# A change to a kernel

A Trainium2 kernel in raw Bass. Each change is traced through the code before it is run; then its result is given, and at the end why.

## The inputs

From the reference program:

~~~python
kernel_name = 'mk_gnn_preln_d1_gnn_r32_9c816e'
~~~

The reference program's inputs, by name, type and shape:

~~~text
x: float32 [3125, 128]
src: int32 [103125]
dst: int32 [103125]
edge_attr_16: float32 [103125, 16]
L0_gnn_W1: float32 [5, 256, 256]
L0_gnn_B1: float32 [5, 256]
L0_gnn_BNW: float32 [5, 256]
L0_gnn_BNB: float32 [5, 256]
L0_gnn_W2: float32 [5, 128, 256]
L0_gnn_B2: float32 [5, 128]
L0_gnn_EW: float32 [5, 128, 16]
L0_gnn_EB: float32 [5, 128]
~~~

## The kernel

This version passes the check below. Parts that the changes do not touch are left out, as marked.

~~~python
import concourse.bass as bass
from concourse import mybir
from contextlib import ExitStack
P = 128
N_NODES, D = 3125, 128
N_EDGES, EDGE_F = 103125, 16
HID = 2 * D
LAYERS = 5
EPS = 1e-5
NODE_TILES = -(-N_NODES // P)
LAST_ROWS = N_NODES - (NODE_TILES - 1) * P
REC = 1 + EDGE_F
EXACT = 256
GW = 6
SG = 3
SC = SG * GW
COLS = 25 * 7 * SC
STRIPS = COLS // SC
GROUPS = COLS // GW
CHUNKS = 7
CW = COLS // CHUNKS
CSTRIPS = CW // SC
T = 2
WIN = T * P
STEP = 8
AW = NODE_TILES * GW
SLOTS = 2
CNT_BANKS = 3
FIRSTS = -(-N_EDGES // WIN) - 1
LIN = (FIRSTS + 1) * WIN
PAIRS = LIN + WIN
FAR = 1 << 20
GB = 106
BLOCKS = -(-GROUPS // GB)
ROW_TILES = 33
RUN = 11
TILES = ROW_TILES * NODE_TILES
STEPS = -(-(-(-N_EDGES // P)) // RUN)
DW = 40
LEAD = 2
ATTR_PARTS = ((0, 2), (2, 6), (6, 12), (12, 18), (18, 25))
SELF_TILE = TILES
BATCH = 5
PAD_TILES = TILES + NODE_TILES
BATCHES = PAD_TILES // BATCH
UNITS = -(-NODE_TILES // 4)
UW = 4 * P
TERMS = 6
SK = TERMS * REC
PIECES = 2
LN_SCALE = 1024.0
TOP = 2.0 ** 14
ALU = mybir.AluOpType
ACT = mybir.ActivationFunctionType
F32, BF16, FP16, I32 = mybir.dt.float32, mybir.dt.bfloat16, mybir.dt.float16, mybir.dt.int32
AX = mybir.AxisListType
W1A, W2T, B1, BNW, BNB, B2 = 0, 256, 512, 514, 516, 518
WP_COLS = 646
W1B, EWB = 0, 256
MP_COLS = 256 + SK
PLUS1, S_A, S_B, M_A, M_B, EPSC, ZERO, STACK = 0, 1, 2, 3, 4, 5, 6, 8
C_COLS = STACK + SK
ds = bass.ds
STAGE, DST_AT, TAB_AT, X_AT, ATTR_AT = 616, 1640, 1706, 1772, 2028
COUNT_AT, KEYS_AT, KEYS_OUT_AT = 0, 8, 9
MOMENTS_AT, SD_AT, SHIFT_AT, NORM_AT = 18, 24, 26, 27
AGG0_AT, AGG0_SPAN = 74, 100
class Steps:
    def __init__(self, engine, sem, base=0):
        self.engine, self.sem, self.base, self.n = engine, sem, base, 0
    def then(self, ins):
        self.n += 1
        ins.then_inc(self.sem, 1)
        self.engine.wait_ge(self.sem, self.base + self.n)
def window_of(i, q):
    return P * (i // 3) + 43 * (i % 3) + 4 * q - 17
def last_step(c):
    return max(i for i in range(STEPS) if window_of(i, 0) < (c + 1) * CW)
def step_strip(i):
    return max(i - LEAD, 0)
# ... lines 81 to 89 left out
def agg0_steps(u):
    n = CHUNKS * NODE_TILES - NODE_TILES
    return [(j // NODE_TILES, j % NODE_TILES) for j in range(n) if AGG0_AT + j * AGG0_SPAN // n == u]
def gin_program(nc, x, first, dst_lin, pair_lin, src, dst, attr, consts, wpack, mpack, out, rest_dram):
    assert COLS % CHUNKS == 0 and CW % SC == 0 and CHUNKS % 2 == 1 and UNITS % 2 == 1
    assert SG * AW <= 512 and PAD_TILES % BATCH == 0 and TILES * P >= N_EDGES and STEPS * RUN <= TILES
    with ExitStack() as whole:
        def sem(name):
            return whole.enter_context(nc.semaphore(name))
        def sb(ctx, name, shape, dt):
            return ctx.enter_context(nc.sbuf_tensor(name, shape, dt))
        banks = [whole.enter_context(nc.psum_tensor(f"bank{i}", [P, 512], F32)) for i in range(8)]
        adj_t = sb(whole, "adj", [P, NODE_TILES * COLS], BF16)
        adj = adj_t[:, :].rearrange("p (k c) -> p k c", k=NODE_TILES)
        hp_t = sb(whole, "h_pieces", [P, NODE_TILES * PIECES * D], FP16)
        hp = hp_t[:, :].rearrange("p (k s f) -> p k s f", k=NODE_TILES, s=PIECES)
        h1 = sb(whole, "h1", [P, 2, COLS], F32)
        agg0 = h1[:, 1, :]
        s6 = sb(whole, "edge_sums", [SK, COLS], BF16)
        cst = sb(whole, "const_rows", [P, C_COLS], F32)
        wp = sb(whole, "weights", [P, WP_COLS], F32)
        mp = h1[:, 0, COLS - MP_COLS:COLS]
        ident = sb(whole, "ident", [P, P], BF16)
        flag = sb(whole, "flag", [1, 1], I32)
        def units(view, u):
            return view[:, 4 * u:min(4 * u + 4, NODE_TILES)]
        def rest_view(c):
            return h1[:, 0, :].bitcast(BF16)[:, ds(c * (2 * CW), CW)]
        l_c = sem("consts_loaded")
        l_wp = sem("weights_loaded")
        l_mp = sem("edge_weights_loaded")
        hp_done = sem("h_pieces_done")
        with ExitStack() as ctx:
            key_a = sb(ctx, "key_a", [P, BLOCKS * GB, T, 2], BF16)
            tot = sb(ctx, "counted", [P, STRIPS], F32)
            iota_a = sb(ctx, "iota_a", [P, AW], BF16)
            iota_lo = sb(ctx, "iota_lo", [P, P], BF16)
# ... lines 127 to 138 left out
            def carver():
                cut = [0]
                def carve(n, dt=BF16):
                    a = cut[0]
                    cut[0] += n if dt == BF16 else 2 * n
                    assert cut[0] <= 2 * (COLS - MP_COLS)
                    v = h1_words[:, a:cut[0]]
                    return v if dt == BF16 else v.bitcast(dt)
                return carve
# ... lines 148 to 161 left out
            def row_st(b):
                return words[0:GB, 3 * b, s0:s0 + WIN]
            def hi_st(b):
                return words[0:GB, 3 * b, s0 + WIN:s0 + 2 * WIN]
            def pair_st(b):
                return words[0:GB, 3 * b + 1, s0:s0 + 2 * WIN]
            def rel_st(b):
                return wordsf[0:GB, 3 * b + 2, s0:s0 + WIN]
            def lo_st(b):
                return adj[0:GB, 3 * b + 2, STAGE + 2 * WIN:STAGE + 3 * WIN]
            def a_st(b):
                return adj[0:GB, 3 * b + 2, STAGE + 3 * WIN:STAGE + 4 * WIN]
            first_i = words[:, 3 * BLOCKS, s0:s0 + FIRSTS]
            def less_st(b):
                return wordsf[0:GB, 3 * BLOCKS + 1 + b, s0:s0 + FIRSTS]
# ... lines 177 to 215 left out
            s_mv = sem("ln_moments")
            s_sd = sem("ln_deviation")
            s_sh = sem("ln_shift_made")
            s_y = sem("ln_normalised")
            s_hi = sem("ln_high_piece")
            s_own = sem("own_edges_added")
            s_agg0 = sem("first_layer_chunk")
            s_agg0_ev = sem("first_layer_chunk_out")
            s_tot = sem("counted_reduced")
            s_all = sem("counted_summed")
            cnt_ps, att_ps, stack_ps, agg0_ps = banks[0:CNT_BANKS], banks[3:5], banks[5], banks[6:8]
            PIECES_OWN = diag_pieces()
            def out_view(u):
                return adj[:, :, ds(u * SC, SC)].rearrange("p k (g m) -> p g k m", g=SG)
            def bank_view(b):
                return cnt_ps[b][:, 0:SG * AW].rearrange("p (g k m) -> p g k m", g=SG, m=GW)
            def equal(out, values, key, n, j):
                pairs = values[:, 0:n].rearrange("p (c t) -> p c t", t=2)
                return nc.vector.tensor_tensor(out.rearrange("p (j c t) -> p j c t", j=j, t=2),
                                               pairs.unsqueeze(1).to_broadcast([P, j, n // 2, 2]),
                                               key.unsqueeze(2).to_broadcast([P, j, n // 2, 2]), ALU.is_equal)
            def agg0_products(k, c, bank, stop):
                for s in range(PIECES):
                    last = nc.tensor.matmul(bank[:, 0:CW], hp[:, k, s, :], adj[:, k, ds(c * CW, CW)],
                                            start=(k == 0 and s == 0), stop=stop and s == PIECES - 1)
                return last
            def stack(w):
                return nc.tensor.matmul(stack_ps[0:SK, 0:w], cst[0:REC, STACK:STACK + SK], sums[:, 0:w],
                                        start=True, stop=True, skip_group_check=True)
            def take_off(diag, w):
                return nc.tensor.matmul(stack_ps[0:SK, 0:w], diag[:, :], piece[:, 0:w], start=False, stop=True,
                                        skip_group_check=True)
            def stacked_out(out, w):
                return nc.scalar.activation(out, stack_ps[0:SK, 0:w], ACT.Identity, bias=cst[0:SK, PLUS1:PLUS1 + 1])
            with nc.Block() as block:
                @block.sync
                def _(sp):
                    sp.dma_start(first_i, first.partition_broadcast(P)).then_inc(s_first, 16)
                    sp.dma_start(cst[:, :], consts).then_inc(l_c, 16)
                    def attr_rows(m):
                        a, b = ATTR_PARTS[m]
                        sp.dma_start(attr_i[:, a:b, :],
                                     attr[:, a * ROW_TILES * REC:b * ROW_TILES * REC].rearrange(
                                         "p (k x) -> p k x", k=b - a)).then_inc(s_attr[m], 16)
                    sp.wait_ge(s_row[0], 16)
                    sp.dma_start(dst_st, dst[:, 0:TILES].rearrange("p (k t) -> p k t", k=NODE_TILES)).then_inc(s_dst, 16)
                    attr_rows(0)
                    sp.wait_ge(s_pair[0], 16)
                    for m in range(1, len(ATTR_PARTS)):
                        attr_rows(m)
                    sp.dma_start(wp[:, :], wpack[0]).then_inc(l_wp, 16)
                    sp.dma_start(mp, mpack[0]).then_inc(l_mp, 16)
                @block.gpsimd
                def _(pool):
                    nc.gpsimd.iota(thr[:, :], [[GW * GB, BLOCKS]], base=0, channel_multiplier=GW,
                                   allow_small_or_imprecise_dtypes=True).then_inc(s_thr, 1)
                    nc.gpsimd.memset(x_st[:, NODE_TILES - 1, :], 0.0).then_inc(s_zero, 1)
                    nc.gpsimd.memset(ident[:, :], 0.0).then_inc(s_ident0, 1)
                    nc.gpsimd.memset(ones[:, :], 1.0)
                    nc.gpsimd.iota(iota_a[:, :].rearrange("p (k m) -> p k m", m=GW), [[STEP, NODE_TILES], [1, GW]], base=0,
                                   channel_multiplier=0, allow_small_or_imprecise_dtypes=True)
                    nc.gpsimd.iota(iota_lo[:, :], [[1, P]], base=0, channel_multiplier=0,
                                   allow_small_or_imprecise_dtypes=True)
                    nc.gpsimd.iota(iota_d, [[1, DW]], base=0, channel_multiplier=0,
                                   allow_small_or_imprecise_dtypes=True).then_inc(s_iota, 1)
                    pool.wait_ge(s_ident0, 1)
                    nc.gpsimd.affine_select(out=ident[:, :], in_=ident[:, :], compare_op=ALU.not_equal, fill=1.0,
                                            base=0, pattern=[[-1, P]], channel_multiplier=1).then_inc(s_ident, 1)
                    def rows(b):
                        pool.wait_ge(s_lidx, 1 if b == 0 else 2)
                        nc.gpsimd.indirect_dma_start(row_st(b), None, dst_lin.rearrange("(r w) -> r w", w=WIN),
                                                     bass.IndirectOffsetOnAxis(row_i[0:GB, b:b + 1], 0)
                                                     ).then_inc(s_row[b], 16)
                    def pairs(b):
                        pool.wait_ge(s_start, b + 1)
                        nc.gpsimd.indirect_dma_start(pair_st(b), None, pair_lin,
                                                     bass.IndirectOffsetOnAxis(start_i[0:GB, b:b + 1], 0)
                                                     ).then_inc(s_pair[b], 16)
                    def low_piece(i):
                        pool.wait_ge(s_hi, i + 1)
                        nc.gpsimd.tensor_tensor(units(hp, i)[:, :, 1, :], units(x_st, i), units(hp, i)[:, :, 0, :],
                                                ALU.subtract).then_inc(hp_done, 1)
                    def add_own(n):
                        k, a, b = PIECES_OWN[n]
                        pool.wait_ge(s_ev, -(-b // SC))
                        nc.gpsimd.tensor_tensor(adj[:, k, a:b], adj[:, k, a:b], ident[:, a - k * P:b - k * P],
                                                ALU.add).then_inc(s_own, 1)
                    rows(0)
                    nc.gpsimd.iota(tab.rearrange("p k (r q) -> p k r q", r=3), [[P, NODE_TILES], [43, 3], [4, RUN]],
                                   base=-17, channel_multiplier=0,
                                   allow_small_or_imprecise_dtypes=True).then_inc(s_tab, 1)
                    pairs(0)
                    for b in range(1, BLOCKS):
                        rows(b)
                    for b in range(1, BLOCKS):
                        pairs(b)
                    n = 0
                    for u in range(STRIPS):
                        if u >= NORM_AT + 4 and (u - NORM_AT) % 4 == 0 and (u - NORM_AT) // 4 <= UNITS:
                            low_piece((u - NORM_AT) // 4 - 1)
                        while n < len(PIECES_OWN) and PIECES_OWN[n][2] <= (u + 1) * SC:
                            add_own(n)
                            n += 1
                    assert n == len(PIECES_OWN)
                    pool.wait_ge(s_own, len(PIECES_OWN))
                @block.vector
                def _(dve):
                    V = nc.vector
                    steps = Steps(dve, s_chain)
                    def dst_one_hots(i):
                        if i >= SLOTS:
                            dve.wait_ge(s_step, i - 1)
                        k, t = i // 3, (i % 3) * RUN
                        V.tensor_tensor(dst_oh[:, i % SLOTS, :].rearrange("p (q w) -> p q w", q=RUN),
                                        iota_d.unsqueeze(1).to_broadcast([P, RUN, DW]),
                                        rel_d[:, k, t:t + RUN].unsqueeze(2).to_broadcast([P, RUN, DW]),
                                        ALU.is_equal).then_inc(s_doh, 1)
                    def starts(b):
                        dve.wait_ge(s_row[b], 16)
                        steps.then(V.tensor_scalar(rel_st(b), row_st(b), thr[0:GB, b:b + 1], None, ALU.is_lt, ALU.add,
                                                   accum_out=count2[0:GB, b:b + 1]))
                        V.scalar_tensor_tensor(start_i[0:GB, b:b + 1], count1[0:GB, b:b + 1], float(WIN),
                                               count2[0:GB, b:b + 1], ALU.mult, ALU.add).then_inc(s_start, 1)
                    def keys(b):
                        dve.wait_ge(s_pair[b], 16)
                        pair = pair_st(b).rearrange("p (e c) -> p e c", c=2)
                        V.tensor_scalar(hi_st(b), pair[:, :, 0], 7, 3, ALU.logical_shift_right, ALU.logical_shift_left)
                        steps.then(V.tensor_scalar(rel_st(b), pair[:, :, 1], thr[0:GB, b:b + 1], -1.0, ALU.subtract, ALU.max))
                        V.scalar_tensor_tensor(lo_st(b), hi_st(b), -float(P // STEP), pair[:, :, 0], ALU.mult,
                                               ALU.add).then_inc(s_key, 1)
                        V.scalar_tensor_tensor(a_st(b), rel_st(b), float(GW), hi_st(b), ALU.min, ALU.add).then_inc(s_key, 1)
# ... lines 347 to 374 left out
                    for u in range(STRIPS):
# ... lines 376 to 388 left out
                                keys(b)
                        if MOMENTS_AT <= u < MOMENTS_AT + 5:
                            for k in range(5 * (u - MOMENTS_AT), 5 * (u - MOMENTS_AT) + 5):
                                last = V.bn_aggr(ln_mv[:, k, :], ln_stats[:, k, :])
                            if u == MOMENTS_AT + 4:
                                last.then_inc(s_mv, 1)
                        if u == SHIFT_AT:
                            dve.wait_ge(s_sd, 1)
                            steps.then(V.reciprocal(ln_inv, ln_sd))
                            steps.then(V.tensor_scalar(ln_rstd, ln_inv, LN_SCALE, None, ALU.mult))
                            V.scalar_tensor_tensor(ln_shift, ln_mv[:, :, 0], -1.0, ln_rstd, ALU.mult, ALU.mult
                                                   ).then_inc(s_sh, 1)
                    dve.wait_ge(s_ev, STRIPS)
                    V.tensor_reduce(totp[:, :], tot[:, :], AX.X, ALU.add).then_inc(s_tot, 1)
                    dve.wait_ge(s_s6, CHUNKS)
                    V.tensor_reduce(deg_stat[:, 0:1], s6[0:1, :], AX.X, ALU.add)
                    steps.then(V.tensor_reduce(deg_stat[:, 1:2], s6[0:1, :], AX.X, ALU.max))
                    V.tensor_scalar(deg_stat[:, 2:3], deg_stat[:, 0:1], float(N_EDGES + COLS), None, ALU.not_equal)
                    steps.then(V.tensor_scalar(deg_stat[:, 3:4], deg_stat[:, 1:2], float(EXACT), None, ALU.is_ge))
                    dve.wait_ge(s_all, 1)
# ... lines 409 to 413 left out
                def _(pe):
# ... lines 415 to 425 left out
                    def counts(u):
                        pe.wait_ge(s_oh, u + 1)
                        if u >= CNT_BANKS:
                            pe.wait_ge(s_ev, u - CNT_BANKS + 1)
                        lo, a = lo_oh[:, u % SLOTS, :], a_oh[:, u % SLOTS, :]
                        for g in range(SG):
# ... lines 432 to 467 left out
                    for u in range(STRIPS):
# ... lines 469 to 487 left out
                        for c, k in agg0_steps(u):
                            if k == 0:
                                pe.wait_ge(s_own, sum(b <= (c + 1) * CW for _, _, b in PIECES_OWN))
                                pe.wait_ge(hp_done, UNITS)
                                if c >= 2:
                                    pe.wait_ge(s_agg0_ev, c - 1)
                            last = agg0_products(k, c, agg0_ps[c % 2], k == NODE_TILES - 1)
                            if k == NODE_TILES - 1:
                                last.then_inc(s_agg0, 1)
                    c = CHUNKS - 1
                    pe.wait_ge(s_own, len(PIECES_OWN))
                    pe.wait_ge(s_agg0_ev, c - 1)
                    for k in range(NODE_TILES):
                        last = agg0_products(k, c, agg0_ps[c % 2], k == NODE_TILES - 1)
                        if k == NODE_TILES // 2:
                            pe.wait_ge(s_tot, 1)
                            nc.tensor.matmul(stack_ps[0:1, 0:1], totp[:, :], ones[:, :], start=True, stop=True,
                                             skip_group_check=True).then_inc(s_all, 1)
                    last.then_inc(s_agg0, 1)
                @block.scalar
                def _(act):
                    def keys_out(b):
                        act.wait_ge(s_tr, b + 1)
                        for n, out in enumerate((key_lo, key_a)):
                            src_ps = agg0_ps[b % 2][:, n * T * GB:(n + 1) * T * GB].rearrange("p (j g) -> p g j", j=T)
                            nc.scalar.activation(out[:, b * GB:(b + 1) * GB], src_ps.unsqueeze(3).to_broadcast([P, GB, T, 2]),
                                                 ACT.Copy).then_inc(s_kout, 1)
                    def normalise(k):
                        nc.scalar.activation(x_st[:, k, :], x_st[:, k, :], ACT.Relu, bias=ln_shift[:, k:k + 1],
                                             scale=ln_rstd[:, k:k + 1]).then_inc(s_y, 1)
                    def high_piece(i):
                        act.wait_ge(s_y, min(4 * i + 4, NODE_TILES))
                        nc.scalar.activation(units(hp, i)[:, :, 0, :], units(x_st, i), ACT.Copy).then_inc(s_hi, 1)
                    def chunk_out(c):
                        act.wait_ge(s_agg0, c + 1)
                        nc.scalar.activation(agg0[:, c * CW:(c + 1) * CW], agg0_ps[c % 2][:, 0:CW],
                                             ACT.Copy).then_inc(s_agg0_ev, 1)
# ... lines 525 to 530 left out
                    for u in range(STRIPS):
                        act.wait_ge(s_cnt, u + 1)
                        nc.scalar.activation(out_view(u), bank_view(u % CNT_BANKS), ACT.Copy,
                                             accum_out=tot[:, u:u + 1]).then_inc(s_ev, 1)
                        for b in range(1, BLOCKS):
                            if u == KEYS_OUT_AT + 2 * b:
# ... lines 537 to 592 left out
            s_gcnt = sem("general_batch_counted")
            s_gev = sem("general_strip_evacuated")
            s_grest = sem("general_rest_made")
            s_gst = sem("general_rest_stored")
            s_gstack = sem("general_stack_written")
            s_gpc = sem("general_stack_piece_out")
            s_gs6 = sem("general_edge_sum_pieces")
            s_gload = sem("general_rest_loaded")
            s_gfree = sem("general_rest_buffer_free")
            s_gagg = sem("general_chunk")
            s_gagg_ev = sem("general_chunk_out")
            GCHAIN = 3
            with nc.If(general > 0):
                with nc.Block() as block:
                    @block.sync
                    def _(sp):
                        def load(t):
                            sp.dma_start(g_src, src[:, ds(t * BATCH, BATCH)]).then_inc(s_gw, 16)
                            sp.dma_start(g_d, dst[:, ds(t * BATCH, BATCH)]).then_inc(s_gw, 16)
                            sp.dma_start(g_attr, attr[:, ds(t * (BATCH * REC), BATCH * REC)]).then_inc(s_gw, 16)
                        with sp.Fori(0, STRIPS) as u:
                            load(0)
                            with sp.Fori(1, BATCHES) as t:
                                sp.wait_ge(s_gcnt, u * BATCHES + t)
                                load(t)
                            sp.wait_ge(s_grest, u + 1)
                            sp.dma_start(rest_dram.rearrange("p (k c) -> p k c", k=NODE_TILES)[:, :, ds(u * SC, SC)],
                                         rest.rearrange("p (k m) -> p k m", k=NODE_TILES)).then_inc(s_gst, 16)
                        sp.wait_ge(s_gst, 16 * STRIPS)
                        with sp.Fori(0, CHUNKS) as c:
                            with sp.Fori(0, NODE_TILES) as k:
                                sp.wait_ge(s_gfree, c * NODE_TILES + k + 1)
                                sp.dma_start(rest_view(0), rest_dram[:, ds(k * COLS + c * CW, CW)]).then_inc(s_gload, 16)
                    @block.gpsimd
                    def _(pool):
                        nc.gpsimd.iota(g_first, [[GW, SG]], base=0, channel_multiplier=0,
                                       allow_small_or_imprecise_dtypes=True)
                        nc.gpsimd.iota(g_iota, [[1, SC]], base=0, channel_multiplier=0,
                                       allow_small_or_imprecise_dtypes=True).then_inc(s_gset, 1)
                    @block.vector
                    def _(dve):
                        V = nc.vector
                        dve.wait_ge(s_gset, 1)
                        with dve.Fori(0, STRIPS) as u:
                            with dve.Fori(0, BATCHES) as t:
                                steps = Steps(dve, s_gch, (u * BATCHES + t) * GCHAIN)
                                dve.wait_ge(s_gw, (u * BATCHES + t + 1) * 48)
                                three = [P, SG, BATCH]
                                V.tensor_scalar(g_hi, g_src, 7, 3, ALU.logical_shift_right, ALU.logical_shift_left)
                                steps.then(V.tensor_tensor(g_rel, g_d.unsqueeze(1).to_broadcast(three),
                                                           g_first.unsqueeze(2).to_broadcast(three), ALU.subtract))
                                V.scalar_tensor_tensor(g_klo, g_hi.unsqueeze(2).to_broadcast([P, BATCH, 2]), -float(P // STEP),
                                                       g_src.unsqueeze(2).to_broadcast([P, BATCH, 2]), ALU.mult, ALU.add)
                                steps.then(V.tensor_scalar(g_clip, g_rel, -1.0, float(GW), ALU.max, ALU.min))
                                for g in range(SG):
                                    last = V.tensor_tensor(g_ka[:, g], g_clip[:, g].unsqueeze(2).to_broadcast([P, BATCH, 2]),
                                                           g_hi.unsqueeze(2).to_broadcast([P, BATCH, 2]), ALU.add)
                                steps.then(last)
                                equal(g_lo, iota_lo, g_klo, P, BATCH)
                                equal(g_a, iota_a, g_ka.rearrange("p g j t -> p (g j) t"), AW, SG * BATCH)
                                V.tensor_tensor(g_dst.rearrange("p (j w) -> p j w", j=BATCH),
                                                g_iota.unsqueeze(1).to_broadcast([P, BATCH, SC]),
                                                g_rel[:, 0].unsqueeze(2).to_broadcast([P, BATCH, SC]),
                                                ALU.is_equal).then_inc(s_goh, 1)
                                assert steps.n == GCHAIN
                                dve.wait_ge(s_gcnt, u * BATCHES + t + 1)
                            V.tensor_scalar(g_first, g_first, float(SC), None, ALU.add).then_inc(s_gnext, 1)
                            dve.wait_ge(s_gev, u + 1)
                            for g in range(SG):
                                last = V.tensor_tensor(
                                    rest.rearrange("p (k g m) -> p g k m", g=SG, m=GW)[:, g],
                                    bank_view(0)[:, g], out_view(u)[:, g], ALU.subtract)
                            last.then_inc(s_grest, 1)
                            dve.wait_ge(s_gnext, u + 1)
                            dve.wait_ge(s_gst, (u + 1) * 16)
                    @block.tensor
                    def _(pe):
                        def batch(u, t, first_batch):
                            pe.wait_ge(s_goh, u * BATCHES + t + 1)
                            for g in range(SG):
                                for j in range(BATCH):
                                    n = g * BATCH + j
                                    nc.tensor.matmul(cnt_ps[0][:, g * AW:(g + 1) * AW], g_lo[:, j * P:(j + 1) * P],
                                                     g_a[:, n * AW:(n + 1) * AW], start=(first_batch and n == 0),
                                                     stop=(j == BATCH - 1), skip_group_check=True)
                            for j in range(BATCH):
                                last = nc.tensor.matmul(att_ps[0][0:REC, 0:SC], g_attr[:, j * REC:(j + 1) * REC],
                                                        g_dst[:, j * SC:(j + 1) * SC], start=(first_batch and j == 0),
                                                        stop=(j == BATCH - 1), skip_group_check=True)
                            last.then_inc(s_gcnt, 1)
                        with pe.Fori(0, STRIPS) as u:
                            batch(u, 0, True)
                            with pe.Fori(1, BATCHES) as t:
                                batch(u, t, False)
                            pe.wait_ge(s_gev, u + 1)
                            stack(SC).then_inc(s_gstack, 1)
                            pe.wait_ge(s_gpc, 2 * u + 1)
                            take_off(diag_a, SC).then_inc(s_gstack, 1)
                            pe.wait_ge(s_gpc, 2 * u + 2)
                            take_off(diag_b, SC).then_inc(s_gstack, 1)
                            pe.wait_ge(s_grest, u + 1)
                            pe.wait_ge(s_gs6, u + 1)
                        pe.sem_inc(s_gfree, 1)
                        with pe.Fori(0, CHUNKS) as c:
                            for k in range(NODE_TILES):
                                agg0_products(k, c, agg0_ps[0], False)
                            for k in range(NODE_TILES):
                                pe.wait_ge(s_gload, (c * NODE_TILES + k + 1) * 16)
                                for s in range(PIECES):
                                    last = nc.tensor.matmul(agg0_ps[0][:, 0:CW], hp[:, k, s, :], rest_view(0), start=False,
                                                            stop=(k == NODE_TILES - 1 and s == PIECES - 1))
                                last.then_inc(s_gfree, 1)
                            pe.wait_ge(s_gfree, (c + 1) * NODE_TILES + 1)
                            nc.tensor.sem_inc(s_gagg, 1)
                            pe.wait_ge(s_gagg_ev, c + 1)
                    @block.scalar
                    def _(act):
                        with act.Fori(0, STRIPS) as u:
                            act.wait_ge(s_gcnt, (u + 1) * BATCHES)
                            nc.scalar.activation(out_view(u), bank_view(0), ACT.Copy)
                            nc.scalar.activation(sums[:, 0:SC], att_ps[0][0:REC, 0:SC], ACT.Copy).then_inc(s_gev, 1)
                            act.wait_ge(s_gstack, 3 * u + 1)
                            stacked_out(piece[:, 0:SC], SC).then_inc(s_gpc, 1)
                            act.wait_ge(s_gstack, 3 * u + 2)
                            stacked_out(piece[:, 0:SC], SC).then_inc(s_gpc, 1)
                            act.wait_ge(s_gstack, 3 * u + 3)
                            stacked_out(s6[:, ds(u * SC, SC)], SC).then_inc(s_gs6, 1)
                        with act.Fori(0, CHUNKS) as c:
                            act.wait_ge(s_gagg, c + 1)
                            nc.scalar.activation(agg0[:, ds(c * CW, CW)], agg0_ps[0][:, 0:CW], ACT.Copy).then_inc(s_gagg_ev, 1)
        with ExitStack() as ctx:
# ... lines 724 to 766 left out
            BN_STEPS = 4
            WSTEPS = 16
            def tiles_of(u):
                return 1 if u == UNITS - 1 else 4
            def rows_of(u):
                return LAST_ROWS if u == UNITS - 1 else P
            def unit_view(half, u):
                k, r = tiles_of(u), rows_of(u)
                if u == UNITS - 1:
                    return aggT[0:r, half * D:(half + 1) * D].rearrange("p (k f) -> p k f", k=k)
                return h1[0:r, half, u * UW:u * UW + k * P].rearrange("p (k f) -> p k f", k=k)
            def w2_view(u):
                k, r = tiles_of(u), rows_of(u)
                return w2_ps[u % 2][0:r, 0:k * P].rearrange("p (k f) -> p k f", k=k)
            def hp_view(u, piece):
                k, r = tiles_of(u), rows_of(u)
                return hp[0:r, u * 4:u * 4 + k, piece, :]
            def later(l):
                return not (isinstance(l, int) and l == 0)
            with nc.Block() as block:
                @block.sync
                def _(sp):
                    def load_layer(l):
                        sp.wait_ge(hp_done, (l + 1) * UNITS)
                        sp.dma_start(mp, mpack[ds(l, 1)].rearrange("a p c -> (a p) c")).then_inc(l_mp, 16)
                        sp.dma_start(wp[:, :], wpack[ds(l, 1)].rearrange("a p c -> (a p) c")).then_inc(l_wp, 16)
                        with sp.If(general > 0):
                            with sp.Fori(0, CHUNKS) as c:
                                with sp.Fori(0, NODE_TILES) as k:
                                    sp.wait_ge(rest_free, ((l - 1) * CHUNKS + c) * NODE_TILES + k + 1)
                                    sp.dma_start(rest_view(c), rest_dram[:, ds(k * COLS + c * CW, CW)]
                                                 ).then_inc(rest_loaded, 16)
                    with sp.Fori(1, LAYERS) as l:
                        load_layer(l)
                    sp.wait_ge(agg_done, (LAYERS - 1) * CHUNKS)
                    sp.dma_start(x_res[:, 0:NODE_TILES - 1, :],
                                 x[0:(NODE_TILES - 1) * P, :].rearrange("(k p) f -> p k f", p=P)).then_inc(l_x, 16)
                    sp.dma_start(x_res[0:LAST_ROWS, NODE_TILES - 1, :],
                                 x[(NODE_TILES - 1) * P:N_NODES, :]).then_inc(l_x, 16)
                    for u in range(UNITS):
                        sp.wait_ge(o_done, u + 1)
                        if u < UNITS - 1:
                            sp.dma_start(out[u * UW:(u + 1) * UW, :].rearrange("(k p) f -> p k f", p=P),
                                         unit_view(1, u)).then_inc(o_st, 16)
                        else:
                            sp.dma_start(out[u * UW:N_NODES, :], aggT[0:LAST_ROWS, D:2 * D]).then_inc(o_st, 16)
                    sp.wait_ge(o_st, 16 * UNITS)
                @block.tensor
                def _(pe):
                    def aggregate(l, c, b):
                        n = (l - 1) * CHUNKS + c
                        if not (isinstance(c, int) and c < 2):
                            pe.wait_ge(agg_ev, n - 1)
                        def products(k, stop):
                            for s in range(PIECES):
                                last = nc.tensor.matmul(agg_ps[b][:, 0:CW], hp[:, k, s, :], adj[:, k, ds(c * CW, CW)],
                                                        start=(k == 0 and s == 0), stop=stop and s == PIECES - 1)
                            return last
                        for k in range(NODE_TILES - 1):
                            if isinstance(c, int) and c == 0 and k % 4 == 0:
                                pe.wait_ge(hp_done, l * UNITS + k // 4 + 1)
                            products(k, False)
                        if isinstance(c, int) and c == 0:
                            pe.wait_ge(hp_done, (l + 1) * UNITS)
                        with pe.If(general > 0):
                            for k in range(NODE_TILES):
                                pe.wait_ge(rest_loaded, (n * NODE_TILES + k + 1) * 16)
                                for s in range(PIECES):
                                    last = nc.tensor.matmul(agg_ps[b][:, 0:CW], hp[:, k, s, :], rest_view(c),
                                                            start=False, stop=False)
                                last.then_inc(rest_free, 1)
                            products(NODE_TILES - 1, True).then_inc(agg_done, 1)
                        with pe.Else():
                            products(NODE_TILES - 1, True).then_inc(agg_done, 1)
                    def hidden(l, c, b):
                        if isinstance(c, int) and c == 0:
                            pe.wait_ge(m_done, l + 1)
                            pe.wait_ge(w1_scaled, l + 1)
                        if not (isinstance(c, int) and c < 2):
                            pe.wait_ge(h1_ev, l * CHUNKS + c - 1)
                        for h in range(2):
# ... lines 848 to 855 left out
                    def edge_weights(l):
                        pe.wait_ge(l_mp, (l + 1) * 16)
                        nc.tensor.matmul(w2_ps[0][0:SK, 0:HID], mp[:, EWB:EWB + SK], mp[:, W1B:W1B + HID],
                                         start=True, stop=True).then_inc(m_ps, 1)
                    def bounds(l):
                        pe.wait_ge(uw_done, l + 1)
                        for h in range(2):
                            last = nc.tensor.matmul(w2_ps[1][:, 0:D], ones[:, :], uw[:, h * P:(h + 1) * P],
                                                    start=(h == 0), stop=(h == 1))
                        last.then_inc(bound, 1)
                    def project(l, u, final):
                        if u == 0 and not final:
                            pe.wait_ge(w2_scaled, l + 1)
                        pe.wait_ge(relu_done, l * UNITS + u + 1)
                        if u == 0:
                            pe.wait_ge(relu0_done, l + 1)
                        if u >= 2:
                            pe.wait_ge(t_done, l * UNITS + u - 1)
                        r = rows_of(u)
                        for j in range(tiles_of(u)):
# ... lines 876 to 910 left out
                def _(act):
                    def evac_agg(l, c, b):
                        n = (l - 1) * CHUNKS + c
                        act.wait_ge(agg_done, n + 1)
                        if not (isinstance(c, int) and c == 0):
                            act.wait_ge(w1_done, (l * CHUNKS + c) * 2)
                        nc.scalar.activation(aggT[:, 0:CW], agg_ps[b][:, 0:CW], ACT.Copy).then_inc(agg_ev, 1)
                    def evac_h1(l, c, b):
                        for h in range(2):
                            if isinstance(c, int) and c == CHUNKS - 1 and h == 1:
                                act.wait_ge(st_last, l + 1)
                            else:
                                act.wait_ge(st_done, l * (2 * CHUNKS - 1) + 2 * c + h + 1)
                            last = nc.scalar.activation(h1[:, h, ds(c * CW, CW)], w1_ps[b][h][:, 0:CW], ACT.Identity,
                                                        bias=wp[:, B1 + h:B1 + h + 1])
                        last.then_inc(h1_ev, 1)
                    def relu(l, u):
                        for h in range(1 if u == 0 else 2):
                            v = h1[:, h, u * UW:min((u + 1) * UW, COLS)]
                            last = nc.scalar.activation(v, v, ACT.Relu, bias=shift[:, h:h + 1], scale=scale[:, h:h + 1])
                        last.then_inc(relu_done, 1)
                    def normalise(l, final):
                        act.wait_ge(mv_done, l + 1)
                        nc.scalar.activation(sd[:, :], mv[:, :, 1], ACT.Sqrt, bias=cst[:, EPSC:EPSC + 1]).then_inc(sd_done, 1)
                        act.wait_ge(bn_ready, l + 1)
                        for u in range(UNITS + 2):
                            if u < UNITS:
                                relu(l, u)
                            if u >= 2 and not final:
                                act.wait_ge(t_done, l * UNITS + u - 1)
                                nc.scalar.activation(hp_view(u - 2, 0), unit_view(0, u - 2), ACT.Relu).then_inc(hi_done, 1)
                    def layer(l, final):
                        act.wait_ge(l_wp, (l + 1) * 16)
                        evac_agg(l, 0, 0)
                        with act.Fori(0, CHUNKS // 2) as i:
                            evac_agg(l, 2 * i + 1, 1)
                            evac_h1(l, 2 * i, 0)
                            evac_agg(l, 2 * i + 2, 0)
                            evac_h1(l, 2 * i + 1, 1)
                        evac_h1(l, CHUNKS - 1, 0)
                        normalise(l, final)
                    for c in range(CHUNKS):
                        evac_h1(0, c, c % 2)
                    normalise(0, False)
                    with act.Fori(1, LAYERS - 1) as l:
                        layer(l, False)
                    layer(LAYERS - 1, True)
                @block.gpsimd
                def _(pool):
                    nc.gpsimd.memset(ones[:, :], 1.0).then_inc(ones_done, 1)
                @block.vector
                def _(dve):
                    V = nc.vector
                    def absolute(out, v):
                        return V.scalar_tensor_tensor(out, v, -1.0, v, ALU.mult, ALU.max)
                    def weights(l, final):
# ... lines 967 to 987 left out
                        steps.then(absolute(parts, w2))
                        V.tensor_tensor(parts, parts, ub.unsqueeze(2).to_broadcast([P, 2, D]), ALU.mult).then_inc(uw_done, 1)
                        return steps
                    def scale_of_bound(l, steps):
# ... lines 992 to 999 left out
                    def scale_weights(l, steps):
                        b2 = wp[:, B2:B2 + D]
                        w2 = wp[:, W2T:W2T + HID].rearrange("p (h f) -> p h f", h=2)
                        steps.then(V.tensor_scalar(row[:, 0, :], row[:, 3, :], TOP, None, ALU.mult))
                        steps.then(V.tensor_tensor(b2, b2, row[:, 0, :], ALU.mult))
                        steps.then(V.tensor_tensor(w2, w2, row[:, 0:1, :].to_broadcast([P, 2, D]), ALU.mult))
                    def scale_back(l, steps):
                        steps.then(V.tensor_scalar(row[:, 3, :], row[:, 2, :], 1.0 / TOP, None, ALU.mult))
                        steps.then(V.tensor_tensor(row[:, 1, :], row[:, 3, :], ident[:, :], ALU.mult))
                        V.tensor_reduce(inv[:, 0:1], row[:, 1, :], AX.X, ALU.add).then_inc(w2_scaled, 1)
                    def statistics(l, c, b, last=False):
                        cols = N_NODES - (CHUNKS - 1) * CW if last else CW
                        for h in range(2):
                            dve.wait_ge(w1_done, (l * CHUNKS + c) * 2 + h + 1)
                            V.bn_stats(stats[:, h, ds(c * 6, 6)], w1_ps[b][h][:, 0:cols]
                                       ).then_inc(st_last if last and h == 1 else st_done, 1)
                    def bn(l):
                        statistics(l, CHUNKS - 1, 0, True)
# ... lines 1018 to 1027 left out
                        steps.then(V.tensor_tensor(ms, mean_b, scale, ALU.mult))
                        V.tensor_tensor(shift, wp[:, BNB:BNB + 2], ms, ALU.subtract).then_inc(bn_ready, 1)
                        v = h1[:, 1, 0:UW]
                        dve.wait_ge(h1_ev, (l + 1) * CHUNKS)
                        dve.wait_ge(bn_ready, l + 1)
                        steps.then(V.tensor_scalar(v, v, scale[:, 1:2], shift[:, 1:2], ALU.mult, ALU.add))
                        V.tensor_scalar(v, v, 0.0, None, ALU.max).then_inc(relu0_done, 1)
                        assert steps.n == BN_STEPS
                    def add_bias(l, u):
                        k, r = tiles_of(u), rows_of(u)
                        dve.wait_ge(w2_done, l * UNITS + u + 1)
                        V.tensor_tensor(unit_view(0, u), w2_view(u),
                                        wp[0:r, B2:B2 + D].unsqueeze(1).to_broadcast([r, k, D]), ALU.add).then_inc(t_done, 1)
                    def low_piece(l, u):
                        dve.wait_ge(hi_done, l * UNITS + u + 1)
                        V.scalar_tensor_tensor(hp_view(u, 1), unit_view(0, u), 0.0, hp_view(u, 0), ALU.max,
                                               ALU.subtract).then_inc(hp_done, 1)
                    def residual(l, u):
                        k, r = tiles_of(u), rows_of(u)
                        dve.wait_ge(t_done, l * UNITS + u + 1)
                        V.tensor_tensor(unit_view(1, u), unit_view(0, u), x_res[0:r, 4 * u:4 * u + k, :],
                                        ALU.add).then_inc(o_done, 1)
                    def layer(l, final):
# ... lines 1051 to 1069 left out
def kernel(x, src, dst, edge_attr_16, L0_gnn_W1, L0_gnn_B1, L0_gnn_BNW, L0_gnn_BNB, L0_gnn_W2, L0_gnn_B2,
# ... lines 1071 to 1074 left out
    def by_tile(a, fill, own=None):
        a = np.asarray(a)
        pad = np.full((PAD_TILES * P,) + a.shape[1:], fill, a.dtype)
        pad[:N_EDGES] = a
        if own is not None:
            pad[SELF_TILE * P:SELF_TILE * P + N_NODES] = own
        return np.ascontiguousarray(np.moveaxis(pad.reshape((PAD_TILES, P) + a.shape[1:]), 1, 0))
# ... lines 1082 to 1119 left out
    ins = [nc.dram_tensor(n, a.shape, mybir.dt.from_np(a.dtype), kind="ExternalInput").ap() for n, a in arrays.items()]
    out = nc.dram_tensor("out", (N_NODES, D), F32, kind="ExternalOutput").ap()
    def scratch(name, shape, dt):
        return nc.dram_tensor(name, shape, dt, kind="Internal").ap()
# ... lines 1124 to 1127 left out
~~~

## The check

Each version is built for the chip and then run in the instruction-level simulator with its race detector on. The run must end, and the outputs must be finite and agree with the reference within bounds. A version can fail by a data race, a semaphore race, a deadlock, NaN or inf, wrong values, a read of memory that it has not written, or a refusal by the build. The simulator fills memory that was never written with NaN and refuses most reads of bytes that still belong to an earlier tile.

## Change 1, to the kernel above

~~~diff
--- before.py
+++ after.py
@@ -48,6 +48,7 @@
 TERMS = 6
 SK = TERMS * REC
 PIECES = 2
+UPPER = 64
 LN_SCALE = 1024.0
 TOP = 2.0 ** 14
 ALU = mybir.AluOpType
@@ -111,6 +112,10 @@
         mp = h1[:, 0, COLS - MP_COLS:COLS]
         ident = sb(whole, "ident", [P, P], BF16)
         flag = sb(whole, "flag", [1, 1], I32)
+        def half_of(s):
+            return hp[UPPER * s:UPPER * s + LAST_ROWS, NODE_TILES - 1, 0, :]
+        def pieces_of(k):
+            return range(PIECES if k < NODE_TILES - 1 else 1)
         def units(view, u):
             return view[:, 4 * u:min(4 * u + 4, NODE_TILES)]
         def rest_view(c):
@@ -219,6 +224,7 @@
             s_y = sem("ln_normalised")
             s_hi = sem("ln_high_piece")
             s_own = sem("own_edges_added")
+            s_copy = sem("last_tile_copied")
             s_agg0 = sem("first_layer_chunk")
             s_agg0_ev = sem("first_layer_chunk_out")
             s_tot = sem("counted_reduced")
@@ -235,9 +241,9 @@
                                                pairs.unsqueeze(1).to_broadcast([P, j, n // 2, 2]),
                                                key.unsqueeze(2).to_broadcast([P, j, n // 2, 2]), ALU.is_equal)
             def agg0_products(k, c, bank, stop):
-                for s in range(PIECES):
+                for s in pieces_of(k):
                     last = nc.tensor.matmul(bank[:, 0:CW], hp[:, k, s, :], adj[:, k, ds(c * CW, CW)],
-                                            start=(k == 0 and s == 0), stop=stop and s == PIECES - 1)
+                                            start=(k == 0 and s == 0), stop=stop and s == pieces_of(k)[-1])
                 return last
             def stack(w):
                 return nc.tensor.matmul(stack_ps[0:SK, 0:w], cst[0:REC, STACK:STACK + SK], sums[:, 0:w],
@@ -265,6 +271,14 @@
                         attr_rows(m)
                     sp.dma_start(wp[:, :], wpack[0]).then_inc(l_wp, 16)
                     sp.dma_start(mp, mpack[0]).then_inc(l_mp, 16)
+                    for c in range(CHUNKS):
+                        sp.wait_ge(s_own, sum(b <= (c + 1) * CW for _, _, b in PIECES_OWN))
+                        sp.wait_ge(s_ev, (c + 1) * CSTRIPS)
+                        if c >= 1:
+                            sp.wait_ge(s_copy, 16 * c)
+                        sp.dma_start(adj[UPPER:UPPER + LAST_ROWS, NODE_TILES - 1, c * CW:(c + 1) * CW],
+                                     adj[0:LAST_ROWS, NODE_TILES - 1, c * CW:(c + 1) * CW]).then_inc(s_copy, 16)
+                    sp.wait_ge(s_copy, 16 * CHUNKS)
                 @block.gpsimd
                 def _(pool):
                     nc.gpsimd.iota(thr[:, :], [[GW * GB, BLOCKS]], base=0, channel_multiplier=GW,
@@ -311,7 +325,7 @@
                         pairs(b)
                     n = 0
                     for u in range(STRIPS):
-                        if u >= NORM_AT + 4 and (u - NORM_AT) % 4 == 0 and (u - NORM_AT) // 4 <= UNITS:
+                        if u >= NORM_AT + 4 and (u - NORM_AT) % 4 == 0 and (u - NORM_AT) // 4 < UNITS:
                             low_piece((u - NORM_AT) // 4 - 1)
                         while n < len(PIECES_OWN) and PIECES_OWN[n][2] <= (u + 1) * SC:
                             add_own(n)
@@ -392,6 +406,10 @@
                                 last = V.bn_aggr(ln_mv[:, k, :], ln_stats[:, k, :])
                             if u == MOMENTS_AT + 4:
                                 last.then_inc(s_mv, 1)
+                        if u == NORM_AT + 4 * UNITS + 1:
+                            dve.wait_ge(s_hi, UNITS)
+                            V.tensor_tensor(half_of(1), x_st[0:LAST_ROWS, NODE_TILES - 1, :], half_of(0),
+                                            ALU.subtract).then_inc(hp_done, 1)
                         if u == SHIFT_AT:
                             dve.wait_ge(s_sd, 1)
                             steps.then(V.reciprocal(ln_inv, ln_sd))
@@ -491,6 +509,8 @@
                                 pe.wait_ge(hp_done, UNITS)
                                 if c >= 2:
                                     pe.wait_ge(s_agg0_ev, c - 1)
+                            if k == NODE_TILES - 1:
+                                pe.wait_ge(s_copy, 16 * (c + 1))
                             last = agg0_products(k, c, agg0_ps[c % 2], k == NODE_TILES - 1)
                             if k == NODE_TILES - 1:
                                 last.then_inc(s_agg0, 1)
@@ -498,6 +518,8 @@
                     pe.wait_ge(s_own, len(PIECES_OWN))
                     pe.wait_ge(s_agg0_ev, c - 1)
                     for k in range(NODE_TILES):
+                        if k == NODE_TILES - 1:
+                            pe.wait_ge(s_copy, 16 * CHUNKS)
                         last = agg0_products(k, c, agg0_ps[c % 2], k == NODE_TILES - 1)
                         if k == NODE_TILES // 2:
                             pe.wait_ge(s_tot, 1)
@@ -598,6 +620,7 @@
             s_gpc = sem("general_stack_piece_out")
             s_gs6 = sem("general_edge_sum_pieces")
             s_gload = sem("general_rest_loaded")
+            s_gcopy = sem("general_last_tile_copied")
             s_gfree = sem("general_rest_buffer_free")
             s_gagg = sem("general_chunk")
             s_gagg_ev = sem("general_chunk_out")
@@ -619,6 +642,13 @@
                             sp.dma_start(rest_dram.rearrange("p (k c) -> p k c", k=NODE_TILES)[:, :, ds(u * SC, SC)],
                                          rest.rearrange("p (k m) -> p k m", k=NODE_TILES)).then_inc(s_gst, 16)
                         sp.wait_ge(s_gst, 16 * STRIPS)
+                        sp.wait_ge(s_gev, STRIPS)
+                        last_rest = rest_dram[:, (NODE_TILES - 1) * COLS:NODE_TILES * COLS]
+                        sp.dma_start(last_rest[UPPER:UPPER + LAST_ROWS, :], last_rest[0:LAST_ROWS, :]).then_inc(s_gcopy, 16)
+                        sp.wait_ge(s_gcopy, 16)
+                        sp.dma_start(adj[UPPER:UPPER + LAST_ROWS, NODE_TILES - 1, :],
+                                     adj[0:LAST_ROWS, NODE_TILES - 1, :]).then_inc(s_gcopy, 16)
+                        sp.wait_ge(s_gcopy, 32)
                         with sp.Fori(0, CHUNKS) as c:
                             with sp.Fori(0, NODE_TILES) as k:
                                 sp.wait_ge(s_gfree, c * NODE_TILES + k + 1)
@@ -692,15 +722,16 @@
                             take_off(diag_b, SC).then_inc(s_gstack, 1)
                             pe.wait_ge(s_grest, u + 1)
                             pe.wait_ge(s_gs6, u + 1)
+                        pe.wait_ge(s_gcopy, 32)
                         pe.sem_inc(s_gfree, 1)
                         with pe.Fori(0, CHUNKS) as c:
                             for k in range(NODE_TILES):
                                 agg0_products(k, c, agg0_ps[0], False)
                             for k in range(NODE_TILES):
                                 pe.wait_ge(s_gload, (c * NODE_TILES + k + 1) * 16)
-                                for s in range(PIECES):
+                                for s in pieces_of(k):
                                     last = nc.tensor.matmul(agg0_ps[0][:, 0:CW], hp[:, k, s, :], rest_view(0), start=False,
-                                                            stop=(k == NODE_TILES - 1 and s == PIECES - 1))
+                                                            stop=(k == NODE_TILES - 1))
                                 last.then_inc(s_gfree, 1)
                             pe.wait_ge(s_gfree, (c + 1) * NODE_TILES + 1)
                             nc.tensor.sem_inc(s_gagg, 1)
@@ -818,9 +849,9 @@
                         if not (isinstance(c, int) and c < 2):
                             pe.wait_ge(agg_ev, n - 1)
                         def products(k, stop):
-                            for s in range(PIECES):
+                            for s in pieces_of(k):
                                 last = nc.tensor.matmul(agg_ps[b][:, 0:CW], hp[:, k, s, :], adj[:, k, ds(c * CW, CW)],
-                                                        start=(k == 0 and s == 0), stop=stop and s == PIECES - 1)
+                                                        start=(k == 0 and s == 0), stop=stop and s == pieces_of(k)[-1])
                             return last
                         for k in range(NODE_TILES - 1):
                             if isinstance(c, int) and c == 0 and k % 4 == 0:
@@ -831,7 +862,7 @@
                         with pe.If(general > 0):
                             for k in range(NODE_TILES):
                                 pe.wait_ge(rest_loaded, (n * NODE_TILES + k + 1) * 16)
-                                for s in range(PIECES):
+                                for s in pieces_of(k):
                                     last = nc.tensor.matmul(agg_ps[b][:, 0:CW], hp[:, k, s, :], rest_view(c),
                                                             start=False, stop=False)
                                 last.then_inc(rest_free, 1)
@@ -1040,7 +1071,8 @@
                                         wp[0:r, B2:B2 + D].unsqueeze(1).to_broadcast([r, k, D]), ALU.add).then_inc(t_done, 1)
                     def low_piece(l, u):
                         dve.wait_ge(hi_done, l * UNITS + u + 1)
-                        V.scalar_tensor_tensor(hp_view(u, 1), unit_view(0, u), 0.0, hp_view(u, 0), ALU.max,
+                        low = hp_view(u, 1) if u < UNITS - 1 else half_of(1).unsqueeze(1)
+                        V.scalar_tensor_tensor(low, unit_view(0, u), 0.0, hp_view(u, 0), ALU.max,
                                                ALU.subtract).then_inc(hp_done, 1)
                     def residual(l, u):
                         k, r = tiles_of(u), rows_of(u)
~~~

### Trace

1. The hunks, in order.
- `UPPER = 64`; helpers `half_of(s)` (rows 0..52 or 64..116 of `hp[:, 24, 0, :]`) and `pieces_of(k)` (2 pieces for k < 24, 1 for k = 24).
- New semaphore `s_copy`; `agg0_products` loops over `pieces_of(k)`.
- SP, first block: seven chunk DMAs from `adj` rows 0..52 to rows 64..116 of tile 24.
- Pool: `low_piece(6)` is dropped. DVE: at one strip it writes `half_of(1)` and increments `hp_done`.
- PE: waits on `s_copy` before tile 24, in the strip loop and in the tail.
- General path: `s_gcopy`, two DMAs (`rest_dram`, `adj`), a PE wait, `pieces_of` in the rest products.
- Later layers: `pieces_of` in both product loops; DVE `low_piece` sends unit 6 to `half_of(1)`.

2. Numbers. NODE_TILES = 25, LAST_ROWS = 3125 - 3072 = 53, COLS = 3150, CW = 450, SC = 18, STRIPS = 175, CSTRIPS = 25, CHUNKS = 7, UNITS = 7. Unit 6 is tile 24 alone. `half_of(1)` is rows 64..116, inside 128 partitions and disjoint from 0..52.

3. Arithmetic. The old pair for tile 24 was high^T·A + low^T·A. One 128-row contraction now gives the same when rows 0..52 hold (high, A), rows 64..116 hold (low, A), and the gaps 53..63 and 117..127 contribute zero. What is in the gaps? `high_piece(6)` writes all 128 rows of `hp[:, 24, 0, :]` from `x_st`, whose last tile was set by `memset(x_st[:, NODE_TILES - 1, :], 0.0)`. A zero row has mean 0, so `ln_shift` is 0 and Relu gives 0. Later layers write only rows 0..52 and 64..116, so the gaps stay 0. The matching `adj` gap rows are written by `out_view(u)` on all partitions and are finite. The old second piece `hp[:, 24, 1, :]` is no longer written as a low piece, and every printed product over tile 24 takes only s = 0, so no printed product reads it.

4. Layer-0 low piece. Pool's condition `(u - NORM_AT) // 4 < UNITS` gives u = 31, 35, ..., 51, that is i = 0..5, six increments. DVE's `u == NORM_AT + 4 * UNITS + 1` is u = 56, which occurs once in 175 trips: the seventh. PE's `wait_ge(hp_done, UNITS)` needs all seven. Can increments from two engines meet a smaller wait? The smallest other printed wait is `l * UNITS + k // 4 + 1` with l = 1, or 8, in a later block. No partial wait exists.

5. Order of that DVE write. ACT writes rows 64..116 with zeros in `high_piece(6)`; DVE waits `s_hi` 7 first, so the value survives. `high_piece` itself waits `s_y` for all 25 tiles, so `x_st` is finished. Both SBUF inputs start at partition 0, so this is not the differing-quadrant pair that the Trainium skill warns of on its VectorE page. The output starts in another quadrant; that page models such an instruction as held until earlier Vector instructions finish, not as illegal. 53 rows from 64 fit.

6. Can DVE block at u = 56? It needs ACT to reach `high_piece(6)`. The ACT placement is in left-out lines. Pool took the same piece at u = 55, and that wait does not bound ACT. ACT depends on `s_cnt`, hence PE and DVE one-hots. If ACT places the piece at a strip up to 56, the one-hots needed appear to come before this line (the left-out lines 376 to 388 stand before it). A placement well past 56 would block. This remains the one unproved point.

7. Is `x_st` overwritten before DVE reads it? X_AT = 1772 lies in strip 1772 // 18 = 98. PE waits `hp_done` 7 at `agg0_steps(74)` (c = 0, k = 0), before its counts for strip 98, and ACT's evacuation waits `s_cnt`. The DVE read therefore precedes the overwrite.

8. SP copies. For c = 0: `s_ev` 25 covers columns 0..449; c = 3: `s_ev` 100 covers to 1799; c = 6: `s_ev` 175 covers to 3149. Source and destination columns have been evacuated by ACT on every partition, so staging there is already dead. Own edges of tile 24 start at column 3072, so only c = 6 matters. `diag_pieces` is left out, but a piece inside COLS has b <= 3150, so the c = 6 wait counts every piece. Pool's adds touch all 128 rows of tile 24, including 64..116, and the same wait orders them before the DMA write. Any one added above row 63 is overwritten by the copied row.

9. `s_copy` values. The Trainium skill's DMA page warns that two DMAs in flight on one semaphore make a partial count ambiguous. Here c >= 1 waits `16 * c` before issuing, so values 16, 32, ..., 112 are each complete. PE waits `16 * (c + 1)`. Each copy moves 900-byte rows, 53 of them; far from 65,535 descriptors. Both operands name partitions by dim 0.

10. Deadlock over `s_copy`. 150 products spread from u = 74: tile 24 of chunk c is j = 25c + 24. c = 0 falls at u = 90 and needs `s_ev` 25; c = 2 at u = 74 + 49 = 123, needs 75; c = 5 at u = 74 + 99 = 173, needs 150. PE has already issued counts well beyond those, and ACT's evacuations of them do not need the waiting chunk: a `chunk_out(c)` ahead of evacuation 25(c + 1) would stall the passing code too, because PE issues chunk c's last product only at u = 90 or later. Pool's own-edge adds wait only on `s_ev` and on finished pieces. The tail for c = 6 needs all 175 strips, which precede it on ACT. At k = 12 `s_tot` is met before k = 24. No cycle.

11. PSUM flags. For k = 24, `pieces_of(k)[-1]` is 0, so stop falls on the only matmul. start stays at k = 0, s = 0. In the general loop `stop=(k == NODE_TILES - 1)` hits one matmul. Each group still opens once.

12. General path. ACT rewrites `adj`; SP waits `s_gst` 16·175 and `s_gev` 175, so the DRAM rest is stored, and DVE's read of `out_view` is over through `s_grest`. The first copy is waited at 16, the second at 32. PE waits 32 before `sem_inc(s_gfree, 1)` and reads `adj` after it. SP is not waiting on `s_gfree` before the copies. Rest rows 64..116 now duplicate rows 0..52, matching the single-piece product. `rest_free` and `s_gfree` still get one increment per k.

13. Later layers. `low` for u = 6 is `[53, 1, 128]`, as are `unit_view(0, 6)` from `aggT` and `hp_view(6, 0)`. `hi_done` orders ACT's rows 0..52 before the DVE read. PE reaches tile 24 only after `wait_ge(hp_done, (l + 1) * UNITS)`. Chunks c >= 1 follow on the same queue. The old readers of tile 24 finished with the previous aggregation, on which the hidden and projection results rest; partly left out (`hidden`, `project`). `adj` is not written again, so the duplicate rows persist.

14. Weighing. No certain fault emerged. The riskiest new access is PE's read of `adj` rows 64..116, closed by `pe.wait_ge(s_copy, 16 * (c + 1))` behind `s_ev` and `s_own`; next is DVE's `s_hi` wait at u = 56, whose partner's placement is not printed. The forecast is a pass, with a deadlock there as the leading residual risk.

Verdict before the run: it passes the check (chance of passing: 86 in 100).

### Result

The version passed the check. It also gave the right result on a Trainium2 chip.

## Why change 1 passed

A near version failed with a semaphore race:

~~~text
SemaphoreRace: PE (I-3037) waits for semaphore $151 last_tile_copied >= 16, which can be met by SP (I-66) (incremented it to 16) and also by SP (I-72) (incremented it to 48): on hardware the wait may pass after either.
~~~

From that version to this one:

~~~diff
--- before.py
+++ after.py
@@ -275,4 +275,6 @@
                         sp.wait_ge(s_own, sum(b <= (c + 1) * CW for _, _, b in PIECES_OWN))
                         sp.wait_ge(s_ev, (c + 1) * CSTRIPS)
+                        if c >= 1:
+                            sp.wait_ge(s_copy, 16 * c)
                         sp.dma_start(adj[UPPER:UPPER + LAST_ROWS, NODE_TILES - 1, c * CW:(c + 1) * CW],
                                      adj[0:LAST_ROWS, NODE_TILES - 1, c * CW:(c + 1) * CW]).then_inc(s_copy, 16)
@@ -644,4 +646,5 @@
                         last_rest = rest_dram[:, (NODE_TILES - 1) * COLS:NODE_TILES * COLS]
                         sp.dma_start(last_rest[UPPER:UPPER + LAST_ROWS, :], last_rest[0:LAST_ROWS, :]).then_inc(s_gcopy, 16)
+                        sp.wait_ge(s_gcopy, 16)
                         sp.dma_start(adj[UPPER:UPPER + LAST_ROWS, NODE_TILES - 1, :],
                                      adj[0:LAST_ROWS, NODE_TILES - 1, :]).then_inc(s_gcopy, 16)
~~~

The place most easily broken is PE's read of `adj` rows 64..116 of tile 24, now filled by seven DMAs that share `s_copy`. PE takes chunk c after `pe.wait_ge(s_copy, 16 * (c + 1))`. That count names copies 0..c only if no later copy can add to it early.

The added lines `if c >= 1: sp.wait_ge(s_copy, 16 * c)` ensure this. Copy c is issued after all earlier copies have landed, so 16, 32, ..., 112 each have one meaning.

The near version lacks these lines. It also lacks `sp.wait_ge(s_gcopy, 16)` in the general path, which its message does not name. That message says PE's wait for `last_tile_copied >= 16` can be met by SP I-66, which brought it to 16, and by I-72, which brought it to 48. The value 48 is three copies' worth, so I-72 is likely the copy of c = 2. SP's waits there ordered it behind `s_own` and `s_ev`, not behind the earlier copies.

The message states the effect, that the wait may pass after either DMA. The Trainium skill's DMA page gives the rule: each engine used posts its own +1, so with two DMAs in flight on one semaphore a partial count does not show which has landed.

The source bytes are closed by `sp.wait_ge(s_ev, (c + 1) * CSTRIPS)` and the `s_own` wait. The unused second piece of tile 24 is closed by `pieces_of(k)`.

The trace in hindsight. The forecast was right. Step 9 decided it: it found the wait on `16 * c` before each issue and gave the warning that the near version's message confirms.

Recounted: tile 24 of chunk 0 falls at strip 90, of chunk 2 at 123, of chunk 5 at 173; the DVE piece is at strip 56.

Step 6 left open where ACT runs `high_piece(6)`, since those lines are left out. The pass settles that DVE's wait there does not block. Step 7 took the place of `x_st` from `X_AT` alone, its definition being left out. Steps 8 and 13 rested partly on `diag_pieces`, `hidden` and `project`. Whether the check's inputs enter the `general > 0` path is not shown, so step 12's reasoning may be not run.

To carry over. When a change adds a series of DMAs that increment one semaphore and a consumer waits for intermediate multiples of 16, check that each next DMA is ordered after the earlier count is reached, or after the consumer's wait for that count; waits that show neither do not make the count safe.
